# A change to a kernel

A Trainium2 kernel in Tile for eight cores. Each change is traced through the code before it is run; then its result is given, and at the end why.

## The inputs

From the reference program:

~~~python
kernel_name = 'mk_seq_postln_d1_jaxref_r8_6d6125'
~~~

The reference program's inputs, by name, type and shape, before any split over the cores:

~~~text
L0_attn_x: bfloat16 [16, 512, 128]
L0_attn_w_qkv: bfloat16 [384, 128]
L0_attn_w_proj: bfloat16 [128, 128]
L0_attn_q_norm_w: bfloat16 [8]
L0_attn_k_norm_w: bfloat16 [8]
L0_ffn_w_q: bfloat16 [2048, 128]
L0_ffn_keys: bfloat16 [8, 32, 2, 128]
L0_ffn_expert_down: bfloat16 [1024, 128]
L0_ffn_expert_up: bfloat16 [1024, 128]
L0_ffn_norm_w: bfloat16 [128]
~~~

## The kernel

This version passes the check below.

~~~python
import numpy as np
import ml_dtypes
import concourse.bass as bass
import concourse.tile as tile
from concourse import mybir
from concourse.masks import make_identity
F = mybir.dt.float32
B = mybir.dt.bfloat16
I32 = mybir.dt.int32
U16 = mybir.dt.uint16
FR = mybir.dt.float32r
H16 = mybir.dt.float16
A = mybir.AluOpType
ACT = mybir.ActivationFunctionType
AX = mybir.AxisListType.X
SCALE = 8.0 ** -0.5
def input_shard_spec():
    return {"L0_attn_x": (("core_a", "core_b", "hbm"), None, None)}
def _rope_consts():
    freqs = (32.0 ** (-np.arange(0, 8, 2, dtype=np.float32) / 8)).astype(np.float32)
    t = np.arange(512, dtype=np.float32)
    ang = t[:, None] * freqs[None, :]
    c, s = np.cos(ang).astype(np.float32), np.sin(ang).astype(np.float32)
    r8 = np.float32(np.sqrt(8.0))
    cc = np.concatenate([c, c], 1) * r8
    ss = np.concatenate([-s, s], 1) * r8
    tab = np.stack([cc, ss], 1)
    return np.ascontiguousarray(tab.reshape(4, 128, 2, 8).transpose(1, 0, 2, 3)).astype(np.float32)
def _code_consts():
    i6 = (0x4000 | (np.arange(64) << 4)).astype(np.uint16)
    j4 = (0x4000 | np.arange(16)).astype(np.uint16)
    row = np.concatenate([np.repeat(i6, 2), np.repeat(j4, 2)])
    return np.ascontiguousarray(np.broadcast_to(row, (128, 160))).view(ml_dtypes.bfloat16)
def kernel(tc, ins, outs):
    nc = tc.nc
    out = outs[0]
    PS = bass.MemoryType.PSUM
    rope_d = nc.inline_tensor(_rope_consts(), name="rope_tab")
    code_d = nc.inline_tensor(_code_consts(), name="code_tab")
    from contextlib import ExitStack
    with ExitStack() as es:
        const = es.enter_context(tc.tile_pool(name="const", bufs=1))
        work = es.enter_context(tc.tile_pool(name="work", bufs=2))
        pw = es.enter_context(tc.tile_pool(name="pw", bufs=6))
        p_sc = es.enter_context(tc.tile_pool(name="p_sc", bufs=2, space=PS))
        p_av = es.enter_context(tc.tile_pool(name="p_av", bufs=2, space=PS))
        p_w = es.enter_context(tc.tile_pool(name="p_w", bufs=2, space=PS))
        p_m = es.enter_context(tc.tile_pool(name="p_m", bufs=2, space=PS))
        xs = const.tile([128, 2, 4, 128], B, name="xs")
        xin = ins["L0_attn_x"]
        for q in range(4):
            (nc.sync if q % 2 == 0 else nc.scalar).dma_start(
                out=xs[:, :, q, :], in_=xin[:, q * 128:(q + 1) * 128, :].rearrange("b p d -> p b d"))
        wqkv = const.tile([128, 3, 128], B, name="wqkv")
        nc.sync.dma_start(out=wqkv[:], in_=ins["L0_attn_w_qkv"][:, :].rearrange("(a p) d -> p a d", p=128))
        rope = const.tile([128, 4, 2, 8], F, name="rope")
        nc.scalar.dma_start(out=rope[:], in_=rope_d[:, :, :, :])
        qkw = const.tile([128, 2, 8], B, name="qkw")
        nc.scalar.dma_start(out=qkw[:, 0, :], in_=ins["L0_attn_q_norm_w"][:].partition_broadcast(128))
        nc.scalar.dma_start(out=qkw[:, 1, :], in_=ins["L0_attn_k_norm_w"][:].partition_broadcast(128))
        wproj = const.tile([128, 128], B, name="wproj")
        nc.sync.dma_start(out=wproj[:], in_=ins["L0_attn_w_proj"][:, :])
        keys = const.tile([128, 2, 2, 128], B, name="keys")
        kin = ins["L0_ffn_keys"][:, :, :, :].rearrange("(a h) n t d -> (h n) a t d", a=2)
        nc.sync.dma_start(out=keys[:], in_=kin)
        wq = const.tile([128, 16, 128], B, name="wq")
        nc.sync.dma_start(out=wq[:], in_=ins["L0_ffn_w_q"][:, :].rearrange("(c p) d -> p c d", p=128))
        edn = const.tile([128, 8, 128], B, name="edn")
        nc.sync.dma_start(out=edn[:], in_=ins["L0_ffn_expert_down"][:, :].rearrange("(c p) d -> p c d", p=128))
        nwb = const.tile([128, 1], B, name="nwb")
        nc.scalar.dma_start(out=nwb[:], in_=ins["L0_ffn_norm_w"][:].rearrange("(p o) -> p o", o=1))
        code = const.tile([128, 160], B, name="code")
        nc.sync.dma_start(out=code[:], in_=code_d[:, :])
        U2 = const.tile([128, 16, 128], B, name="U2")
        for g in range(2):
            nc.sync.dma_start(out=U2[64 * g:64 * g + 64],
                              in_=ins["L0_ffn_expert_up"][:, :].rearrange("(i j) d -> i j d", j=16))
        ident = const.tile([128, 128], B, name="ident")
        make_identity(nc, ident[:])
        eps = const.tile([128, 4], F, name="eps")
        nc.vector.memset(eps[:, 0:1], 8e-6)
        nc.vector.memset(eps[:, 1:2], 1e-5)
        nc.vector.memset(eps[:, 2:3], 1e-11)
        QB = const.tile([128, 2, 2, 2, 16, 32], H16, name="QB")
        nc.gpsimd.memset(QB[:, :, :, :, :, 24:32], 0.0)
        nc.gpsimd.memset(QB[:, :, :, 1, :, 24:25], 1.0)
        vext = const.tile([128, 2, 4, 16, 18], FR, name="vext")
        ones = const.tile([128, 2], F, name="ones")
        nc.gpsimd.memset(ones[:, 0:1], 1.0)
        nc.gpsimd.memset(ones[:, 1:2], 0.0)
        for k in range(2):
            nc.gpsimd.tensor_copy(vext[:, :, :, :, 8 + 9 * k].rearrange("p a b c -> p (a b c)"), ones[:, k:k + 1].to_broadcast([128, 128]))
        identh = const.tile([128, 128], H16, name="identh")
        nc.gpsimd.tensor_copy(identh[:], ident[:])
        ident32 = const.tile([128, 128], F, name="ident32")
        nc.gpsimd.tensor_copy(ident32[:], ident[:])
        QZ = [const.tile([128, 2, 4, 4, 128], H16, name=f"QZ{i}") for i in range(2)]
        for i in range(2):
            nc.gpsimd.memset(QZ[i][:].rearrange("p a b c d -> p (a b c d)").bitcast(I32), 0)
        pack = const.tile([128, 8, 2, 32], I32, name="pack")
        nc.gpsimd.iota(pack[:, :, 0, :], pattern=[[0, 8], [1, 32]], base=0, channel_multiplier=0)
        nc.gpsimd.iota(pack[:, :, 1, :], pattern=[[0, 8], [1, 32]], base=0, channel_multiplier=0)
        nc.scalar.preload_act_table_set("natural_log_exp_and_others")
        AB = const.tile([128, 4, 2, 2, 8], F, name="AB")
        for i in range(2):
            nc.vector.tensor_tensor(AB[:, :, 0, i, :], rope[:, :, 0, :],
                                    qkw[:, i, :].unsqueeze(1).to_broadcast([128, 4, 8]), A.mult)
            for hf in range(2):
                nc.vector.tensor_tensor(AB[:, :, 1, i, hf * 4:hf * 4 + 4], rope[:, :, 1, hf * 4:hf * 4 + 4],
                                        qkw[:, i, 4 - hf * 4:8 - hf * 4].unsqueeze(1).to_broadcast([128, 4, 4]), A.mult)
        wqkvT = const.tile([128, 3, 128], B, name="wqkvT")
        pt = p_m.tile([128, 3, 128], B, name="ptw", tag="m")
        for a in range(3):
            nc.tensor.transpose(pt[:, a, :], wqkv[:, a, :], ident[:])
        nc.vector.tensor_copy(wqkvT[:], pt[:])
        xT = const.tile([128, 4, 2, 128], B, name="xT")
        KT = const.tile([128, 4, 2, 4, 128], H16, name="KT")
        for q in range(4):
            pt = p_m.tile([128, 2, 128], B, name="ptx", tag="m")
            for b in range(2):
                nc.tensor.transpose(pt[:, b, :], xs[:, b, q, :], ident[:])
            nc.scalar.copy(xT[:, q], pt[:])
        wpT = const.tile([128, 128], F, name="wpT")
        pt = p_m.tile([128, 128], B, name="ptp", tag="m")
        nc.tensor.transpose(pt[:], wproj[:], ident[:])
        nc.scalar.copy(wpT[:], pt[:])
        MH = const.tile([128, 512], B, name="MH")
        ML = const.tile([128, 512], B, name="ML")
        DT = const.tile([128, 16, 64], B, name="DT")
        def weights():
            nw = const.tile([128, 1], F, name="nw")
            nc.vector.tensor_copy(nw[:], nwb[:])
            kT = const.tile([128, 2, 2, 128], B, name="kT")
            pt = p_m.tile([128, 2, 2, 128], B, name="ptk", tag="m")
            for a in range(2):
                for t in range(2):
                    nc.tensor.transpose(pt[:, a, t, :], keys[:, a, t, :], ident[:])
            nc.scalar.copy(kT[:], pt[:])
            pm = p_m.tile([128, 8, 2, 32], F, name="pmM", tag="m")
            for h in range(8):
                for t in range(2):
                    nc.tensor.matmul(pm[:, h, t, :], lhsT=wq[:, 2 * h + t, :],
                                     rhs=kT[:, h // 4, t, (h % 4) * 32:(h % 4) * 32 + 32], start=True, stop=True)
            pmf = pm[:].rearrange("p a b c -> p (a b c)")
            nc.scalar.activation(MH[:], pmf, ACT.Copy, scale=nw[:, 0:1])
            nc.vector.scalar_tensor_tensor(ML[:], pmf, nw[:, 0:1], MH[:], A.mult, A.subtract)
            for hf in range(2):
                pt = p_m.tile([128, 4, 8, 16], B, name="ptd", tag="m")
                for c in range(4):
                    nc.tensor.transpose(pt[:, c].rearrange("p a b -> p (a b)"), edn[:, hf * 4 + c, :], ident[:])
                nc.scalar.activation(DT[:, :, hf * 32:hf * 32 + 32],
                                     pt[:].rearrange("p c i j -> p j (c i)"), ACT.Copy, scale=nw[:, 0:1])
        def rstd(dst, src, bias, scale=1.0):
            nc.scalar.activation(dst, src, ACT.Ln, bias=bias, scale=scale)
        def attn(q):
            t1 = work.tile([128, 2, 2, 16, 2, 4], F, name="t1")
            t2 = work.tile([128, 2, 2, 16, 2, 4], F, name="t2")
            sq = work.tile([128, 2, 256], F, name="sq")
            for b in range(2):
                ps = p_m.tile([128, 384], F, name="psq", tag="m")
                nc.tensor.matmul(ps[:], lhsT=xT[:, q, b, :], rhs=wqkvT[:].rearrange("p a b -> p (a b)"), start=True, stop=True)
                nc.scalar.activation(sq[:, b, :], ps[:, 0:256], ACT.Square)
                qk = ps[:, 0:256].rearrange("p (k h f e) -> p k h f e", k=2, h=16, f=2)
                nc.vector.tensor_tensor(
                    t1[:, b].rearrange("p k h f e -> p k h (f e)"),
                    ps[:, 0:256].rearrange("p (k h e) -> p k h e", k=2, h=16),
                    AB[:, q, 0].unsqueeze(2).to_broadcast([128, 2, 16, 8]), A.mult)
                for hf in range(2):
                    nc.vector.tensor_tensor(
                        t2[:, b, :, :, hf, :], qk[:, :, :, 1 - hf, :],
                        AB[:, q, 1, :, hf * 4:hf * 4 + 4].unsqueeze(2).to_broadcast([128, 2, 16, 4]), A.mult)
                vv = ps[:, 256:384].rearrange("p (h d) -> p h d", h=16)
                nc.scalar.copy(vext[:, b, q, :, 0:8], vv)
                nc.vector.tensor_tensor(vext[:, b, q, :, 9:17], vv, vext[:, b, q, :, 0:8], A.subtract)
            ss = work.tile([128, 64], F, name="ss")
            nc.vector.reduce_sum(ss[:], sq[:].rearrange("p b (h d) -> p (b h) d", d=8), axis=AX)
            rs = work.tile([128, 64], F, name="rs")
            rstd(rs[:], ss[:], eps[:, 0:1])
            nc.scalar.activation(rs[:], rs[:], ACT.Exp, scale=-0.5)
            f3 = lambda t: t[:].rearrange("p b k h f e -> p (b k h) (f e)")
            nc.gpsimd.tensor_tensor(f3(t1), f3(t1), f3(t2), A.add)
            nc.gpsimd.tensor_tensor(f3(t2), f3(t1), rs[:].unsqueeze(2).to_broadcast([128, 64, 8]), A.mult)
            u = f3(t2)
            qb = QB[:, q % 2]
            hi = qb[:, :, :, :, 0:8].rearrange("p b k h e -> p (b k h) e")
            nc.scalar.copy(hi, u)
            for k in range(2):
                nc.gpsimd.tensor_copy(qb[:, :, k, :, 8 + 8 * k:16 + 8 * k], qb[:, :, k, :, 0:8])
                uu = u.rearrange("p (b k h) e -> p b k h e", b=2, k=2)
                nc.vector.tensor_tensor(qb[:, :, k, :, 16 - 8 * k:24 - 8 * k], uu[:, :, k], qb[:, :, k, :, 0:8], A.subtract)
            qz = QZ[q % 2]
            for k in (1, 0):
                pt = p_m.tile([128, 2, 4, 128], H16, name="ptq", tag="m")
                for b in range(2):
                    for c in range(4):
                        nc.tensor.transpose(pt[:, b, c, :], qb[:, b, k, c * 4:c * 4 + 4, :].rearrange("p h e -> p (h e)"), identh[:])
                if k == 1:
                    nc.scalar.copy(KT[:, q], pt[:])
                else:
                    for g in range(4):
                        sl = slice(32 * g, 32 * g + 32)
                        if g % 2:
                            nc.scalar.copy(qz[sl, :, :, g, :], pt[sl])
                        else:
                            nc.vector.tensor_copy(qz[sl, :, :, g, :], pt[sl])
            av = [p_av.tile([128, 16, 18], F, name="av") for b in range(2)]
            first = [True, True]
            for kt in range(q + 1):
                for b in range(2):
                    for c in range(4):
                        sc = p_sc.tile([128, 4, 128], F, name="sc")
                        nc.tensor.matmul(sc[:].rearrange("p g t -> p (g t)"), lhsT=KT[:, kt, b, c, :],
                                         rhs=qz[:, b, c].rearrange("p g t -> p (g t)"), start=True, stop=True)
                        P = pw.tile([128, 4, 128], FR, name="P")
                        nc.scalar.activation(P[:], sc[:], ACT.Exp, scale=SCALE)
                        if kt == q:
                            nc.gpsimd.affine_select(out=P[:], in_=P[:], pattern=[[0, 4], [1, 128]], compare_op=A.is_ge,
                                                    fill=0.0, base=0, channel_multiplier=-1)
                        for g in range(4):
                            h = c * 4 + g
                            nc.tensor.matmul(av[b][:, h, :], lhsT=P[:, g, :], rhs=vext[:, b, kt, h, :],
                                             start=first[b], stop=(kt == q and h == 15), skip_group_check=True)
                            first[b] = False
            on = work.tile([128, 2, 16, 8], F, name="on")
            for b in range(2):
                rd = work.tile([128, 16, 1], F, name="rd")
                nc.vector.reciprocal(rd[:], av[b][:, :, 8:9])
                nc.vector.tensor_copy(on[:, b], av[b][:, :, 9:17])
                nc.vector.tensor_tensor(on[:, b], av[b][:, :, 0:8], on[:, b], A.add)
                nc.vector.tensor_tensor(on[:, b], on[:, b], rd[:].to_broadcast([128, 16, 8]), A.mult)
            pt = p_m.tile([128, 2, 128], F, name="pto", tag="m")
            for b in range(2):
                nc.tensor.transpose(pt[:, b, :], on[:, b].rearrange("p h e -> p (h e)"), ident32[:])
            onT = work.tile([128, 2, 128], F, name="onT")
            nc.scalar.copy(onT[:], pt[:])
            y = p_m.tile([128, 2, 128], F, name="y", tag="m")
            for b in range(2):
                nc.tensor.matmul(y[:, b, :], lhsT=onT[:, b, :], rhs=wpT[:], start=True, stop=False)
                nc.tensor.matmul(y[:, b, :], lhsT=xT[:, q, b, :], rhs=ident[:], start=False, stop=True)
            st = work.tile([128, 2, 6], F, name="st")
            ag = work.tile([128, 2, 2], F, name="ag")
            for b in range(2):
                nc.vector.bn_stats(st[:, b, :], y[:, b, :])
                nc.vector.bn_aggr(ag[:, b, :], st[:, b, :])
            L = work.tile([128, 2, 2], F, name="L")
            rstd(L[:, 0, :], ag[:, :, 1], eps[:, 1:2])
            rstd(L[:, 1, :], ag[:, :, 1], eps[:, 2:3], 1.0 + 1e-6)
            R = work.tile([128, 2, 2], F, name="R")
            nc.scalar.activation(R[:], L[:], ACT.Exp, scale=-0.5)
            NR = work.tile([128, 2, 2], F, name="NR")
            nc.vector.scalar_tensor_tensor(NR[:], ag[:, :, 0].unsqueeze(1).to_broadcast([128, 2, 2]), -1.0, R[:], A.mult, A.mult)
            x2 = work.tile([128, 2, 128], F, name="x2", bufs=4)
            xn = work.tile([128, 2, 128], F, name="xn")
            for b in range(2):
                nc.scalar.activation(xn[:, b, :], y[:, b, :], ACT.Identity, scale=R[:, 1, b:b + 1], bias=NR[:, 1, b:b + 1])
            for b in range(2):
                nc.scalar.activation(x2[:, b, :], y[:, b, :], ACT.Identity, scale=R[:, 0, b:b + 1], bias=NR[:, 0, b:b + 1])
            pt = p_m.tile([128, 2, 128], F, name="ptn", tag="m")
            for b in range(2):
                nc.tensor.transpose(pt[:, b, :], xn[:, b, :], ident32[:])
            xnT = work.tile([128, 2, 2, 128], B, name="xnT", bufs=4)
            nc.scalar.copy(xnT[:, 0], pt[:])
            nc.vector.tensor_tensor(xnT[:, 1], pt[:], xnT[:, 0], A.subtract)
            return x2, xnT
        def ffn(q, x2, xnT):
            Sp = work.tile([128, 2, 8, 2, 32], F, name="Sp")
            top = work.tile([128, 16, 2, 8], F, name="top")
            for b in range(2):
                S = p_m.tile([128, 512], F, name="S", tag="m")
                nc.tensor.matmul(S[:], lhsT=xnT[:, 0, b, :], rhs=MH[:], start=True, stop=False)
                nc.tensor.matmul(S[:], lhsT=xnT[:, 0, b, :], rhs=ML[:], start=False, stop=False)
                nc.tensor.matmul(S[:], lhsT=xnT[:, 1, b, :], rhs=MH[:], start=False, stop=True)
                nc.vector.scalar_tensor_tensor(Sp[:, b].rearrange("p h t n -> p (h t n)").bitcast(I32), S[:].bitcast(I32), -32,
                                               pack[:].rearrange("p h t n -> p (h t n)"), A.bitwise_and, A.bitwise_or)
                for h in range(8):
                    for t in range(2):
                        nc.vector.max(top[:, b * 8 + h, t, :], Sp[:, b, h, t, :])
            tc_ = work.tile([128, 16, 2, 8], I32, name="tcode")
            nc.vector.tensor_scalar(tc_[:, :, 0, :], top[:, :, 0, :].bitcast(I32), 31, 5, A.bitwise_and, A.logical_shift_left)
            nc.vector.tensor_scalar(tc_[:, :, 1, :], top[:, :, 1, :].bitcast(I32), 31, None, A.bitwise_and)
            cand = work.tile([128, 16, 20], F, name="cand")
            ccod = work.tile([128, 16, 20], I32, name="ccod")
            for dst, src in ((cand, top), (ccod, tc_)):
                s1, s2 = src[:, :, 0, :], src[:, :, 1, :]
                nc.gpsimd.tensor_tensor(dst[:, :, 0:8], s1[:, :, 0:1].to_broadcast([128, 16, 8]), s2, A.add)
                nc.gpsimd.tensor_tensor(dst[:, :, 8:12], s1[:, :, 1:2].to_broadcast([128, 16, 4]), s2[:, :, 0:4], A.add)
                nc.gpsimd.tensor_tensor(dst[:, :, 12:16].rearrange("p h (a b) -> p h a b", a=2),
                                        s1[:, :, 2:4].unsqueeze(3).to_broadcast([128, 16, 2, 2]),
                                        s2[:, :, 0:2].unsqueeze(2).to_broadcast([128, 16, 2, 2]), A.add)
                nc.gpsimd.tensor_tensor(dst[:, :, 16:20], s1[:, :, 4:8], s2[:, :, 0:1].to_broadcast([128, 16, 4]), A.add)
            cref = work.tile([128, 16, 1], F, name="cref")
            nc.vector.tensor_tensor(cref[:], cand[:, :, 11:12], cand[:, :, 15:16], A.max)
            nc.gpsimd.tensor_tensor(cand[:], cand[:], cref[:].to_broadcast([128, 16, 20]), A.subtract)
            cp = work.tile([128, 16, 20], F, name="cp")
            nc.vector.scalar_tensor_tensor(cp[:].bitcast(I32), cand[:].bitcast(I32), -1024, ccod[:], A.bitwise_and, A.bitwise_or)
            sel = work.tile([128, 128], F, name="sel")
            for h in range(16):
                nc.vector.max(sel[:, h * 8:h * 8 + 8], cp[:, h, :])
            dec = work.tile([128, 3, 128], B, name="dec")
            lo = sel[:].bitcast(U16).rearrange("p (a b) -> p a b", b=2)[:, :, 0]
            nc.vector.tensor_scalar(dec[:, 0, :].bitcast(U16), lo, 0x3F0, 0x4000, A.bitwise_and, A.bitwise_or)
            nc.vector.tensor_scalar(dec[:, 1, :].bitcast(U16), lo, 0xF, 0x4000, A.bitwise_and, A.bitwise_or)
            nc.vector.tensor_tensor(dec[:, 2, :].rearrange("p (h k) -> p h k", k=8), sel[:].rearrange("p (h k) -> p h k", k=8),
                                    cref[:].to_broadcast([128, 16, 8]), A.add)
            pt = p_m.tile([128, 3, 128], B, name="ptc", tag="m")
            for i in range(3):
                nc.tensor.transpose(pt[:, i, :], dec[:, i, :], ident[:])
            cT = work.tile([128, 3, 128], B, name="cT")
            nc.scalar.activation(cT[:], pt[:], ACT.Relu)
            pair = lambda i, n: cT[:, i, :].rearrange("p (a b) -> p a b", b=2).unsqueeze(2).to_broadcast([128, 64, n, 2])
            O = work.tile([128, 64, 64, 2], B, name="O")
            nc.vector.tensor_tensor(O[:], pair(0, 64),
                                    code[:, 0:128].rearrange("p (i b) -> p i b", b=2).unsqueeze(1).to_broadcast([128, 64, 64, 2]), A.is_equal)
            Bv = work.tile([128, 64, 16, 2], B, name="Bv")
            nc.vector.tensor_tensor(Bv[:], pair(1, 16),
                                    code[:, 128:160].rearrange("p (i b) -> p i b", b=2).unsqueeze(1).to_broadcast([128, 64, 16, 2]), A.is_equal)
            nc.vector.tensor_tensor(Bv[:], Bv[:], pair(2, 16), A.mult)
            Gs = work.tile([128, 16, 2, 64], B, name="Gs")
            for c in range(4):
                pg = p_m.tile([128, 4, 2, 64], F, name="pg", tag="m")
                for jj in range(4):
                    for g in range(2):
                        nc.tensor.matmul(pg[64 * g:64 * g + 64, jj], lhsT=DT[:, c * 4 + jj, :],
                                         rhs=xnT[:, 0, :, 64 * g:64 * g + 64], start=True, stop=True,
                                         tile_position=(0, 64 * g), skip_group_check=True)
                nc.scalar.activation(Gs[:, c * 4:c * 4 + 4], pg[:], ACT.Gelu)
            H = work.tile([128, 16, 2, 64], B, name="H")
            for c in range(2):
                for b in range(2):
                    w = p_w.tile([128, 32, 16], F, name="w")
                    for tt in range(32):
                        for g in range(2):
                            tok = g * 64 + c * 32 + tt
                            nc.tensor.matmul(w[64 * g:64 * g + 64, tt, :], lhsT=O[64 * b:64 * b + 64, tok // 2, :, tok % 2],
                                             rhs=Bv[64 * b:64 * b + 64, tok // 2, :, tok % 2], start=True, stop=True,
                                             tile_position=(64 * b, 64 * g), skip_group_check=True)
                    nc.vector.tensor_tensor(H[:, :, b, c * 32:c * 32 + 32], w[:].rearrange("p t j -> p j t"),
                                            Gs[:, :, b, c * 32:c * 32 + 32], A.mult)
            uo = p_m.tile([128, 2, 128], F, name="uo", tag="m")
            for b in range(2):
                for j in range(16):
                    for g in range(2):
                        nc.tensor.matmul(uo[64 * g:64 * g + 64, b, :], lhsT=H[64 * g:64 * g + 64, j, b, :],
                                         rhs=U2[64 * g:64 * g + 64, j, :], start=(j == 0), stop=(j == 15),
                                         tile_position=(64 * g, 64 * g), skip_group_check=True)
            z = work.tile([128, 2, 128], F, name="z")
            nc.vector.tensor_tensor(z[:], uo[:], x2[:], A.add)
            st = work.tile([128, 2, 6], F, name="st2")
            ag = work.tile([128, 2, 2], F, name="ag2")
            for b in range(2):
                nc.vector.bn_stats(st[:, b, :], z[:, b, :])
                nc.vector.bn_aggr(ag[:, b, :], st[:, b, :])
            R = work.tile([128, 2], F, name="R2")
            rstd(R[:], ag[:, :, 1], eps[:, 1:2])
            nc.scalar.activation(R[:], R[:], ACT.Exp, scale=-0.5)
            ob = work.tile([128, 2, 128], B, name="ob", bufs=4)
            for b in range(2):
                nc.vector.tensor_scalar(ob[:, b, :], z[:, b, :], ag[:, b, 0:1], R[:, b:b + 1], A.subtract, A.mult)
            return ob
        def gather(q, ob):
            every = work.tile([128, 8, 2, 128], B, name="every", bufs=4)
            with tc.collective(replica_groups=[list(range(8))], shared_outs=[every[:]], sems=1) as cc:
                (recv,) = cc.sems
                cc.remote_dma_broadcast_einops(every[:].rearrange("p r b d -> p r (b d)"), ob[:].rearrange("p b d -> p (b d)"),
                                               remote_sem=recv, repeat="R p f -> S p R f")
                cc.wait_inc(recv, 16, acquire=[every[:]])
            nc.sync.dma_start(out=out[:, q * 128:(q + 1) * 128, :].rearrange("c p d -> p c d"),
                              in_=every[:].rearrange("p r b d -> p (r b) d"))
        a = {0: attn(0)}
        weights()
        a[1] = attn(1)
        for q in range(4):
            ob = ffn(q, *a[q])
            if q + 2 < 4:
                a[q + 2] = attn(q + 2)
            gather(q, ob)
~~~

## The check

Each version is built for the chip and then run in the instruction-level simulator with its race detector on. The run must end, and the outputs must be finite and agree with the reference within bounds. A version can fail by a data race, a semaphore race, a deadlock, NaN or inf, wrong values, a read of memory that it has not written, or a refusal by the build. The simulator fills memory that was never written with NaN and refuses most reads of bytes that still belong to an earlier tile. Tile gives a tile its slot at its first write; tiles of one tag take their slots in the order in which the code first writes them, while other ready work may be reordered; a deadlock over slots is found when the kernel is built.

## Change 1, to the kernel above

~~~diff
--- before.py
+++ after.py
@@ -26,6 +26,14 @@
     ss = np.concatenate([-s, s], 1) * r8
     tab = np.stack([cc, ss], 1)
     return np.ascontiguousarray(tab.reshape(4, 128, 2, 8).transpose(1, 0, 2, 3)).astype(np.float32)
+def _comb_consts():
+    m = np.zeros((4, 32, 4, 9), np.float32)
+    for c in range(4):
+        for e in range(8):
+            m[c, e, c, e] = 1.0
+            m[c, 9 + e, c, e] = 1.0
+        m[c, 8, c, 8] = 1.0
+    return m.reshape(128, 36)
 def _code_consts():
     i6 = (0x4000 | (np.arange(64) << 4)).astype(np.uint16)
     j4 = (0x4000 | np.arange(16)).astype(np.uint16)
@@ -36,16 +44,17 @@
     out = outs[0]
     PS = bass.MemoryType.PSUM
     rope_d = nc.inline_tensor(_rope_consts(), name="rope_tab")
+    comb_d = nc.inline_tensor(_comb_consts(), name="comb_tab")
     code_d = nc.inline_tensor(_code_consts(), name="code_tab")
     from contextlib import ExitStack
     with ExitStack() as es:
         const = es.enter_context(tc.tile_pool(name="const", bufs=1))
         work = es.enter_context(tc.tile_pool(name="work", bufs=2))
-        pw = es.enter_context(tc.tile_pool(name="pw", bufs=6))
+        pw = es.enter_context(tc.tile_pool(name="pw", bufs=3))
         p_sc = es.enter_context(tc.tile_pool(name="p_sc", bufs=2, space=PS))
-        p_av = es.enter_context(tc.tile_pool(name="p_av", bufs=2, space=PS))
-        p_w = es.enter_context(tc.tile_pool(name="p_w", bufs=2, space=PS))
-        p_m = es.enter_context(tc.tile_pool(name="p_m", bufs=2, space=PS))
+        p_o = es.enter_context(tc.tile_pool(name="p_o", bufs=1, space=PS))
+        p_m = es.enter_context(tc.tile_pool(name="p_m", bufs=1, space=PS))
+        p_f = es.enter_context(tc.tile_pool(name="p_f", bufs=2, space=PS))
         xs = const.tile([128, 2, 4, 128], B, name="xs")
         xin = ins["L0_attn_x"]
         for q in range(4):
@@ -69,6 +78,8 @@
         nc.sync.dma_start(out=edn[:], in_=ins["L0_ffn_expert_down"][:, :].rearrange("(c p) d -> p c d", p=128))
         nwb = const.tile([128, 1], B, name="nwb")
         nc.scalar.dma_start(out=nwb[:], in_=ins["L0_ffn_norm_w"][:].rearrange("(p o) -> p o", o=1))
+        comb = const.tile([128, 36], F, name="comb")
+        nc.scalar.dma_start(out=comb[:], in_=comb_d[:, :])
         code = const.tile([128, 160], B, name="code")
         nc.sync.dma_start(out=code[:], in_=code_d[:, :])
         U2 = const.tile([128, 16, 128], B, name="U2")
@@ -84,19 +95,17 @@
         QB = const.tile([128, 2, 2, 2, 16, 32], H16, name="QB")
         nc.gpsimd.memset(QB[:, :, :, :, :, 24:32], 0.0)
         nc.gpsimd.memset(QB[:, :, :, 1, :, 24:25], 1.0)
-        vext = const.tile([128, 2, 4, 16, 18], FR, name="vext")
+        vext = const.tile([128, 2, 4, 16, 32], FR, name="vext")
         ones = const.tile([128, 2], F, name="ones")
         nc.gpsimd.memset(ones[:, 0:1], 1.0)
         nc.gpsimd.memset(ones[:, 1:2], 0.0)
-        for k in range(2):
-            nc.gpsimd.tensor_copy(vext[:, :, :, :, 8 + 9 * k].rearrange("p a b c -> p (a b c)"), ones[:, k:k + 1].to_broadcast([128, 128]))
+        vx = vext[:].rearrange("p a b c e -> p (a b c) e")
+        nc.gpsimd.tensor_copy(vx[:, :, 8:9], ones[:, 0:1].unsqueeze(1).to_broadcast([128, 128, 1]))
+        nc.gpsimd.tensor_copy(vx[:, :, 17:32], ones[:, 1:2].unsqueeze(1).to_broadcast([128, 128, 15]))
         identh = const.tile([128, 128], H16, name="identh")
         nc.gpsimd.tensor_copy(identh[:], ident[:])
         ident32 = const.tile([128, 128], F, name="ident32")
         nc.gpsimd.tensor_copy(ident32[:], ident[:])
-        QZ = [const.tile([128, 2, 4, 4, 128], H16, name=f"QZ{i}") for i in range(2)]
-        for i in range(2):
-            nc.gpsimd.memset(QZ[i][:].rearrange("p a b c d -> p (a b c d)").bitcast(I32), 0)
         pack = const.tile([128, 8, 2, 32], I32, name="pack")
         nc.gpsimd.iota(pack[:, :, 0, :], pattern=[[0, 8], [1, 32]], base=0, channel_multiplier=0)
         nc.gpsimd.iota(pack[:, :, 1, :], pattern=[[0, 8], [1, 32]], base=0, channel_multiplier=0)
@@ -152,85 +161,84 @@
                                      pt[:].rearrange("p c i j -> p j (c i)"), ACT.Copy, scale=nw[:, 0:1])
         def rstd(dst, src, bias, scale=1.0):
             nc.scalar.activation(dst, src, ACT.Ln, bias=bias, scale=scale)
-        def attn(q):
-            t1 = work.tile([128, 2, 2, 16, 2, 4], F, name="t1")
-            t2 = work.tile([128, 2, 2, 16, 2, 4], F, name="t2")
+        def front(q):
+            t1 = work.tile([128, 2, 2, 16, 8], F, name="t1")
+            t2 = work.tile([128, 2, 2, 16, 8], F, name="t2")
             sq = work.tile([128, 2, 256], F, name="sq")
-            for b in range(2):
-                ps = p_m.tile([128, 384], F, name="psq", tag="m")
-                nc.tensor.matmul(ps[:], lhsT=xT[:, q, b, :], rhs=wqkvT[:].rearrange("p a b -> p (a b)"), start=True, stop=True)
-                nc.scalar.activation(sq[:, b, :], ps[:, 0:256], ACT.Square)
-                qk = ps[:, 0:256].rearrange("p (k h f e) -> p k h f e", k=2, h=16, f=2)
-                nc.vector.tensor_tensor(
-                    t1[:, b].rearrange("p k h f e -> p k h (f e)"),
-                    ps[:, 0:256].rearrange("p (k h e) -> p k h e", k=2, h=16),
-                    AB[:, q, 0].unsqueeze(2).to_broadcast([128, 2, 16, 8]), A.mult)
-                for hf in range(2):
-                    nc.vector.tensor_tensor(
-                        t2[:, b, :, :, hf, :], qk[:, :, :, 1 - hf, :],
-                        AB[:, q, 1, :, hf * 4:hf * 4 + 4].unsqueeze(2).to_broadcast([128, 2, 16, 4]), A.mult)
-                vv = ps[:, 256:384].rearrange("p (h d) -> p h d", h=16)
-                nc.scalar.copy(vext[:, b, q, :, 0:8], vv)
-                nc.vector.tensor_tensor(vext[:, b, q, :, 9:17], vv, vext[:, b, q, :, 0:8], A.subtract)
+            ps = p_sc.tile([128, 2, 512], F, name="psq", tag="sc")
+            for b in range(2):
+                nc.tensor.matmul(ps[:, b, 0:384], lhsT=xT[:, q, b, :], rhs=wqkvT[:].rearrange("p a b -> p (a b)"), start=True, stop=True)
+            nc.scalar.activation(sq[:], ps[:, :, 0:256], ACT.Square)
+            qk = ps[:, :, 0:256].rearrange("p b (k h e) -> p b k h e", k=2, h=16)
+            bc = lambda ap, n: ap.unsqueeze(1).unsqueeze(3).to_broadcast([128, 2, 2, 16, n])
+            nc.vector.tensor_tensor(t1[:], qk, bc(AB[:, q, 0], 8), A.mult)
+            for hf in range(2):
+                nc.vector.tensor_tensor(t2[:, :, :, :, hf * 4:hf * 4 + 4], qk[:, :, :, :, 4 - hf * 4:8 - hf * 4],
+                                        bc(AB[:, q, 1, :, hf * 4:hf * 4 + 4], 4), A.mult)
+            vv = ps[:, :, 256:384].rearrange("p b (h d) -> p b h d", h=16)
+            nc.scalar.copy(vext[:, :, q, :, 0:8], vv)
             ss = work.tile([128, 64], F, name="ss")
             nc.vector.reduce_sum(ss[:], sq[:].rearrange("p b (h d) -> p (b h) d", d=8), axis=AX)
+            nc.vector.tensor_tensor(vext[:, :, q, :, 9:17], vv, vext[:, :, q, :, 0:8], A.subtract)
             rs = work.tile([128, 64], F, name="rs")
             rstd(rs[:], ss[:], eps[:, 0:1])
             nc.scalar.activation(rs[:], rs[:], ACT.Exp, scale=-0.5)
-            f3 = lambda t: t[:].rearrange("p b k h f e -> p (b k h) (f e)")
+            f3 = lambda t: t[:].rearrange("p b k h e -> p (b k h) e")
             nc.gpsimd.tensor_tensor(f3(t1), f3(t1), f3(t2), A.add)
             nc.gpsimd.tensor_tensor(f3(t2), f3(t1), rs[:].unsqueeze(2).to_broadcast([128, 64, 8]), A.mult)
-            u = f3(t2)
             qb = QB[:, q % 2]
-            hi = qb[:, :, :, :, 0:8].rearrange("p b k h e -> p (b k h) e")
-            nc.scalar.copy(hi, u)
-            for k in range(2):
-                nc.gpsimd.tensor_copy(qb[:, :, k, :, 8 + 8 * k:16 + 8 * k], qb[:, :, k, :, 0:8])
-                uu = u.rearrange("p (b k h) e -> p b k h e", b=2, k=2)
-                nc.vector.tensor_tensor(qb[:, :, k, :, 16 - 8 * k:24 - 8 * k], uu[:, :, k], qb[:, :, k, :, 0:8], A.subtract)
-            qz = QZ[q % 2]
+            pt = p_sc.tile([128, 2, 2, 4, 128], H16, name="ptq", tag="sc")
+            QT = work.tile([128, 2, 4, 128], H16, name="QT")
             for k in (1, 0):
-                pt = p_m.tile([128, 2, 4, 128], H16, name="ptq", tag="m")
+                s0 = 16 if k else 8
+                for f in (0, s0):
+                    (nc.scalar.copy if k else nc.gpsimd.tensor_copy)(qb[:, :, k, :, f:f + 8], t2[:, :, k])
+                nc.vector.tensor_tensor(qb[:, :, k, :, 24 - s0:32 - s0] if k else qb[:, :, k, :, 16:24],
+                                        t2[:, :, k], qb[:, :, k, :, 0:8], A.subtract)
                 for b in range(2):
                     for c in range(4):
-                        nc.tensor.transpose(pt[:, b, c, :], qb[:, b, k, c * 4:c * 4 + 4, :].rearrange("p h e -> p (h e)"), identh[:])
-                if k == 1:
-                    nc.scalar.copy(KT[:, q], pt[:])
-                else:
-                    for g in range(4):
-                        sl = slice(32 * g, 32 * g + 32)
-                        if g % 2:
-                            nc.scalar.copy(qz[sl, :, :, g, :], pt[sl])
-                        else:
-                            nc.vector.tensor_copy(qz[sl, :, :, g, :], pt[sl])
-            av = [p_av.tile([128, 16, 18], F, name="av") for b in range(2)]
-            first = [True, True]
-            for kt in range(q + 1):
-                for b in range(2):
-                    for c in range(4):
-                        sc = p_sc.tile([128, 4, 128], F, name="sc")
-                        nc.tensor.matmul(sc[:].rearrange("p g t -> p (g t)"), lhsT=KT[:, kt, b, c, :],
-                                         rhs=qz[:, b, c].rearrange("p g t -> p (g t)"), start=True, stop=True)
-                        P = pw.tile([128, 4, 128], FR, name="P")
+                        nc.tensor.transpose(pt[:, k, b, c, :], qb[:, b, k, c * 4:c * 4 + 4, :].rearrange("p h e -> p (h e)"), identh[:])
+                nc.scalar.copy(KT[:, q] if k else QT[:], pt[:, k])
+            return QT
+        def units(q, QT):
+            Osb = work.tile([128, 2, 4, 128], F, name="Osb")
+            for b in range(2):
+                O = p_o.tile([128, 4, 128], F, name="O")
+                for kt in range(q + 1):
+                    for gp in range(2):
+                        sc = p_sc.tile([128, 2, 4, 128], F, name="sc", tag="sc")
+                        for c in range(4):
+                            for j in range(2):
+                                r = 32 * (2 * gp + j)
+                                nc.tensor.matmul(sc[:, j, c, :], lhsT=KT[r:r + 32, kt, b, c, :], rhs=QT[r:r + 32, b, c, :],
+                                                 start=True, stop=True, tile_position=(r, 0), skip_group_check=True)
+                        P = pw.tile([128, 2, 4, 128], FR, name="P")
                         nc.scalar.activation(P[:], sc[:], ACT.Exp, scale=SCALE)
                         if kt == q:
-                            nc.gpsimd.affine_select(out=P[:], in_=P[:], pattern=[[0, 4], [1, 128]], compare_op=A.is_ge,
+                            nc.gpsimd.affine_select(out=P[:], in_=P[:], pattern=[[0, 8], [1, 128]], compare_op=A.is_ge,
                                                     fill=0.0, base=0, channel_multiplier=-1)
-                        for g in range(4):
-                            h = c * 4 + g
-                            nc.tensor.matmul(av[b][:, h, :], lhsT=P[:, g, :], rhs=vext[:, b, kt, h, :],
-                                             start=first[b], stop=(kt == q and h == 15), skip_group_check=True)
-                            first[b] = False
-            on = work.tile([128, 2, 16, 8], F, name="on")
-            for b in range(2):
-                rd = work.tile([128, 16, 1], F, name="rd")
-                nc.vector.reciprocal(rd[:], av[b][:, :, 8:9])
-                nc.vector.tensor_copy(on[:, b], av[b][:, :, 9:17])
-                nc.vector.tensor_tensor(on[:, b], av[b][:, :, 0:8], on[:, b], A.add)
-                nc.vector.tensor_tensor(on[:, b], on[:, b], rd[:].to_broadcast([128, 16, 8]), A.mult)
+                        for j in range(2):
+                            g = 2 * gp + j
+                            for c in range(4):
+                                nc.tensor.matmul(O[32 * c:32 * c + 32, g, :], lhsT=vext[:, b, kt, 4 * c + g, :], rhs=P[:, j, c, :],
+                                                 start=(kt == 0 and g == 0), stop=(kt == q and g == 3),
+                                                 tile_position=(0, 32 * c), skip_group_check=True)
+                        yield
+                nc.scalar.copy(Osb[:, b], O[:])
+            pv = p_m.tile([128, 2, 4, 36], F, name="pv", tag="m")
+            for b in range(2):
+                for g in range(4):
+                    nc.tensor.matmul(pv[:, b, g, :], lhsT=Osb[:, b, g, :], rhs=comb[:], start=True, stop=True)
+            pvv = pv[:].rearrange("p b g (c e) -> p (b g) c e", c=4)
+            rd = work.tile([128, 8, 4, 1], F, name="rd")
+            nc.vector.reciprocal(rd[:], pvv[:, :, :, 8:9])
+            on = work.tile([128, 2, 4, 4, 8], F, name="on")
+            for b in range(2):
+                nc.vector.tensor_tensor(on[:, b].rearrange("p c g e -> p g c e"), pvv[:, 4 * b:4 * b + 4, :, 0:8],
+                                        rd[:, 4 * b:4 * b + 4].to_broadcast([128, 4, 4, 8]), A.mult)
             pt = p_m.tile([128, 2, 128], F, name="pto", tag="m")
             for b in range(2):
-                nc.tensor.transpose(pt[:, b, :], on[:, b].rearrange("p h e -> p (h e)"), ident32[:])
+                nc.tensor.transpose(pt[:, b, :], on[:, b].rearrange("p c g e -> p (c g e)"), ident32[:])
             onT = work.tile([128, 2, 128], F, name="onT")
             nc.scalar.copy(onT[:], pt[:])
             y = p_m.tile([128, 2, 128], F, name="y", tag="m")
@@ -243,30 +251,30 @@
                 nc.vector.bn_stats(st[:, b, :], y[:, b, :])
                 nc.vector.bn_aggr(ag[:, b, :], st[:, b, :])
             L = work.tile([128, 2, 2], F, name="L")
-            rstd(L[:, 0, :], ag[:, :, 1], eps[:, 1:2])
-            rstd(L[:, 1, :], ag[:, :, 1], eps[:, 2:3], 1.0 + 1e-6)
+            rstd(L[:, 0, :], ag[:, :, 1], eps[:, 2:3], 1.0 + 1e-6)
+            rstd(L[:, 1, :], ag[:, :, 1], eps[:, 1:2])
             R = work.tile([128, 2, 2], F, name="R")
-            nc.scalar.activation(R[:], L[:], ACT.Exp, scale=-0.5)
-            NR = work.tile([128, 2, 2], F, name="NR")
-            nc.vector.scalar_tensor_tensor(NR[:], ag[:, :, 0].unsqueeze(1).to_broadcast([128, 2, 2]), -1.0, R[:], A.mult, A.mult)
-            x2 = work.tile([128, 2, 128], F, name="x2", bufs=4)
-            xn = work.tile([128, 2, 128], F, name="xn")
-            for b in range(2):
-                nc.scalar.activation(xn[:, b, :], y[:, b, :], ACT.Identity, scale=R[:, 1, b:b + 1], bias=NR[:, 1, b:b + 1])
-            for b in range(2):
-                nc.scalar.activation(x2[:, b, :], y[:, b, :], ACT.Identity, scale=R[:, 0, b:b + 1], bias=NR[:, 0, b:b + 1])
+            nc.scalar.activation(R[:, 0], L[:, 0], ACT.Exp, scale=-0.5)
+            xn = work.tile([128, 2, 128], F, name="xn", bufs=3)
+            for b in range(2):
+                nc.vector.tensor_scalar(xn[:, b, :], y[:, b, :], ag[:, b, 0:1], R[:, 0, b:b + 1], A.subtract, A.mult)
+            nc.gpsimd.tensor_tensor(L[:, 1], L[:, 1], L[:, 0], A.subtract)
+            nc.scalar.activation(R[:, 1], L[:, 1], ACT.Exp, scale=-0.5)
+            x2 = work.tile([128, 2, 128], F, name="x2", bufs=3)
+            nc.gpsimd.tensor_tensor(x2[:], xn[:], R[:, 1].unsqueeze(2).to_broadcast([128, 2, 128]), A.mult)
             pt = p_m.tile([128, 2, 128], F, name="ptn", tag="m")
             for b in range(2):
                 nc.tensor.transpose(pt[:, b, :], xn[:, b, :], ident32[:])
-            xnT = work.tile([128, 2, 2, 128], B, name="xnT", bufs=4)
+            xnT = work.tile([128, 2, 2, 128], B, name="xnT", bufs=3)
             nc.scalar.copy(xnT[:, 0], pt[:])
             nc.vector.tensor_tensor(xnT[:, 1], pt[:], xnT[:, 0], A.subtract)
-            return x2, xnT
-        def ffn(q, x2, xnT):
+            att[q] = (x2, xnT)
+        def ffn(q):
+            x2, xnT = att[q]
             Sp = work.tile([128, 2, 8, 2, 32], F, name="Sp")
             top = work.tile([128, 16, 2, 8], F, name="top")
             for b in range(2):
-                S = p_m.tile([128, 512], F, name="S", tag="m")
+                S = p_f.tile([128, 512], F, name="S", tag="f")
                 nc.tensor.matmul(S[:], lhsT=xnT[:, 0, b, :], rhs=MH[:], start=True, stop=False)
                 nc.tensor.matmul(S[:], lhsT=xnT[:, 0, b, :], rhs=ML[:], start=False, stop=False)
                 nc.tensor.matmul(S[:], lhsT=xnT[:, 1, b, :], rhs=MH[:], start=False, stop=True)
@@ -275,6 +283,7 @@
                 for h in range(8):
                     for t in range(2):
                         nc.vector.max(top[:, b * 8 + h, t, :], Sp[:, b, h, t, :])
+            yield
             tc_ = work.tile([128, 16, 2, 8], I32, name="tcode")
             nc.vector.tensor_scalar(tc_[:, :, 0, :], top[:, :, 0, :].bitcast(I32), 31, 5, A.bitwise_and, A.logical_shift_left)
             nc.vector.tensor_scalar(tc_[:, :, 1, :], top[:, :, 1, :].bitcast(I32), 31, None, A.bitwise_and)
@@ -302,41 +311,52 @@
             nc.vector.tensor_scalar(dec[:, 1, :].bitcast(U16), lo, 0xF, 0x4000, A.bitwise_and, A.bitwise_or)
             nc.vector.tensor_tensor(dec[:, 2, :].rearrange("p (h k) -> p h k", k=8), sel[:].rearrange("p (h k) -> p h k", k=8),
                                     cref[:].to_broadcast([128, 16, 8]), A.add)
-            pt = p_m.tile([128, 3, 128], B, name="ptc", tag="m")
+            pt = p_f.tile([128, 3, 128], B, name="ptc", tag="f")
             for i in range(3):
                 nc.tensor.transpose(pt[:, i, :], dec[:, i, :], ident[:])
             cT = work.tile([128, 3, 128], B, name="cT")
             nc.scalar.activation(cT[:], pt[:], ACT.Relu)
-            pair = lambda i, n: cT[:, i, :].rearrange("p (a b) -> p a b", b=2).unsqueeze(2).to_broadcast([128, 64, n, 2])
-            O = work.tile([128, 64, 64, 2], B, name="O")
-            nc.vector.tensor_tensor(O[:], pair(0, 64),
-                                    code[:, 0:128].rearrange("p (i b) -> p i b", b=2).unsqueeze(1).to_broadcast([128, 64, 64, 2]), A.is_equal)
-            Bv = work.tile([128, 64, 16, 2], B, name="Bv")
-            nc.vector.tensor_tensor(Bv[:], pair(1, 16),
-                                    code[:, 128:160].rearrange("p (i b) -> p i b", b=2).unsqueeze(1).to_broadcast([128, 64, 16, 2]), A.is_equal)
-            nc.vector.tensor_tensor(Bv[:], Bv[:], pair(2, 16), A.mult)
+            yield
+            pair = lambda c, i, n: (cT[:, i, :].rearrange("p (g c a b) -> p c g a b", g=2, c=2, b=2)[:, c]
+                                    .unsqueeze(3).to_broadcast([128, 2, 16, n, 2]))
+            ref = lambda lo, n: (code[:, lo:lo + 2 * n].rearrange("p (i b) -> p i b", b=2)
+                                 .unsqueeze(1).unsqueeze(1).to_broadcast([128, 2, 16, n, 2]))
+            O = work.tile([128, 2, 2, 16, 64, 2], B, name="Oh")
+            Bv = work.tile([128, 2, 2, 16, 16, 2], B, name="Bv")
+            for c in range(2):
+                nc.vector.tensor_tensor(O[:, c], pair(c, 0, 64), ref(0, 64), A.is_equal)
+                nc.vector.tensor_tensor(Bv[:, c], pair(c, 1, 16), ref(128, 16), A.is_equal)
+                nc.vector.tensor_tensor(Bv[:, c], Bv[:, c], pair(c, 2, 16), A.mult)
+                yield
             Gs = work.tile([128, 16, 2, 64], B, name="Gs")
-            for c in range(4):
-                pg = p_m.tile([128, 4, 2, 64], F, name="pg", tag="m")
-                for jj in range(4):
+            pgs = []
+            for c in range(2):
+                pg = p_sc.tile([128, 8, 2, 64], F, name="pg", tag="sc")
+                for jj in range(8):
                     for g in range(2):
-                        nc.tensor.matmul(pg[64 * g:64 * g + 64, jj], lhsT=DT[:, c * 4 + jj, :],
+                        nc.tensor.matmul(pg[64 * g:64 * g + 64, jj], lhsT=DT[:, c * 8 + jj, :],
                                          rhs=xnT[:, 0, :, 64 * g:64 * g + 64], start=True, stop=True,
                                          tile_position=(0, 64 * g), skip_group_check=True)
-                nc.scalar.activation(Gs[:, c * 4:c * 4 + 4], pg[:], ACT.Gelu)
+                pgs.append(pg)
+            with tc.high_priority():
+                for c in range(2):
+                    gi = nc.scalar.activation(Gs[:, c * 8:c * 8 + 8], pgs[c][:], ACT.Gelu)
+                with tc.issue_after(gi.ins):
+                    nc.scalar.preload_act_table_set("natural_log_exp_and_others")
+            yield
             H = work.tile([128, 16, 2, 64], B, name="H")
             for c in range(2):
                 for b in range(2):
-                    w = p_w.tile([128, 32, 16], F, name="w")
+                    w = p_f.tile([128, 32, 16], F, name="w", tag="f")
                     for tt in range(32):
                         for g in range(2):
-                            tok = g * 64 + c * 32 + tt
-                            nc.tensor.matmul(w[64 * g:64 * g + 64, tt, :], lhsT=O[64 * b:64 * b + 64, tok // 2, :, tok % 2],
-                                             rhs=Bv[64 * b:64 * b + 64, tok // 2, :, tok % 2], start=True, stop=True,
+                            nc.tensor.matmul(w[64 * g:64 * g + 64, tt, :], lhsT=O[64 * b:64 * b + 64, c, g, tt // 2, :, tt % 2],
+                                             rhs=Bv[64 * b:64 * b + 64, c, g, tt // 2, :, tt % 2], start=True, stop=True,
                                              tile_position=(64 * b, 64 * g), skip_group_check=True)
                     nc.vector.tensor_tensor(H[:, :, b, c * 32:c * 32 + 32], w[:].rearrange("p t j -> p j t"),
                                             Gs[:, :, b, c * 32:c * 32 + 32], A.mult)
-            uo = p_m.tile([128, 2, 128], F, name="uo", tag="m")
+                    yield
+            uo = p_f.tile([128, 2, 128], F, name="uo", tag="f")
             for b in range(2):
                 for j in range(16):
                     for g in range(2):
@@ -356,9 +376,9 @@
             ob = work.tile([128, 2, 128], B, name="ob", bufs=4)
             for b in range(2):
                 nc.vector.tensor_scalar(ob[:, b, :], z[:, b, :], ag[:, b, 0:1], R[:, b:b + 1], A.subtract, A.mult)
-            return ob
+            gather(q, ob)
         def gather(q, ob):
-            every = work.tile([128, 8, 2, 128], B, name="every", bufs=4)
+            every = work.tile([128, 8, 2, 128], B, name="every", bufs=2)
             with tc.collective(replica_groups=[list(range(8))], shared_outs=[every[:]], sems=1) as cc:
                 (recv,) = cc.sems
                 cc.remote_dma_broadcast_einops(every[:].rearrange("p r b d -> p r (b d)"), ob[:].rearrange("p b d -> p (b d)"),
@@ -366,11 +386,34 @@
                 cc.wait_inc(recv, 16, acquire=[every[:]])
             nc.sync.dma_start(out=out[:, q * 128:(q + 1) * 128, :].rearrange("c p d -> p c d"),
                               in_=every[:].rearrange("p r b d -> p (r b) d"))
-        a = {0: attn(0)}
+        att = {}
+        def run(g, n=None):
+            while n is None or n > 0:
+                if next(g, 1) == 1:
+                    return
+                n = None if n is None else n - 1
+        run(units(0, front(0)))
         weights()
-        a[1] = attn(1)
-        for q in range(4):
-            ob = ffn(q, *a[q])
-            if q + 2 < 4:
-                a[q + 2] = attn(q + 2)
-            gather(q, ob)
+        f = ffn(0)
+        next(f)
+        for q in range(1, 5):
+            u = None
+            if q < 4:
+                u = units(q, front(q))
+            next(f)
+            if u:
+                run(u, 2 * (q + 1))
+            next(f)
+            if u:
+                run(u, 2 * (q + 1))
+            next(f)
+            next(f)
+            if u:
+                run(u)
+                fn = ffn(q)
+                next(f)
+                next(f)
+                next(fn)
+            run(f)
+            if u:
+                f = fn
~~~

### Trace

1. Hunks in order.
- `_comb_consts` and `comb` add a [128, 36] fp32 table, loaded on the scalar queue.
- Pools: `pw` goes from 6 to 3 slots, `p_av` and `p_w` go, and `p_o` (1), `p_m` (1) and `p_f` (2) stand beside `p_sc` (2).
- `vext` widens from 18 to 32 columns per head; `QZ` goes.
- `front` batches both b into `psq` [128,2,512] and puts all transposes into one `ptq`, both on tag `sc`.
- `units` uses row-tiled scores, column-tiled AV with float32r operands, and a `comb` matmul.
- The norm tail derives `x2` from `xn`.
- `ffn` becomes a generator with `O`/`Bv` split by c, `pg` on tag `sc`, and Gelu under high priority. `every` goes to 2 slots.
- The driver interleaves the generators.

2. PSUM space. `psq` is 2·512·4 = 4096 B, `ptq` is 2·2·4·128·2 = 4096 B, and `sc` and `pg` are 4096 B each: 2 banks × 2 slots = 4. `O` takes 1, `p_m` 1 (`pmM` is 2048 B), `p_f` 2. The total is 8 banks, which fits.

3. SBUF space. `vext` gains 7168 B per partition, `comb` 160, `QT` 2×2048, `Osb` 2×4096; `xn`'s third slot adds 1024 and `rd` a little. `QZ` frees 16384, two `every` slots 8192, and `x2`/`xnT` 2048. `P` stays at 12288 B (3×4096 against 6×2048). The net is a decrease of almost 6 KiB, so space closes.

4. Generator counts. `ffn` yields after S (1), `cT` (2), O c=0 (3), O c=1 (4), Gelu (5) and four w tiles (6–9). For q=1, `units` yields 2·2·2 = 8 times and each `run(u, 4)` covers one b. `run(u)` then finishes and sets `att[1]` before `next(fn)` reads it. For q=4, `u` is None and `run(f)` drains from yield 5. Every `next` finds a yield, so no StopIteration escapes.

5. Can slots deadlock? With one `p_m` slot the order is `pv`, `pto`, `y`, `ptn`. The last readers of `y` are the `xn` tensor_scalars, before `ptn`'s transposes; `x2` now reads `xn`. The two `pg` tiles hold both `sc` slots, but only their Gelus are needed to free them, and no `sc` tile is first written between them. In `p_f` the order is ptc, w, w, S, S, w, w, uo, `ptc` consumed by ScalarE and each of the others by VectorE before a later tile needs its slot. No cycle appears.

6. Score matmuls. For gp=0, j=0 writes `sc[:, 0]` from row tile 0 and j=1 writes `sc[:, 1]` from row tile 32. Each j plane is 4·128·4 = 2048 B, one bank. Do two row tiles share a bank? No: gp=1 (rows 64 and 96) lands in the next slot, and reuse of a slot waits for Exp. Values: q holds hi,hi,lo and k holds hi,lo,hi; column 24 is 1 for k and 0 for q. The product is right, and zero rows no longer need `QZ`.

7. AV accumulation. `start=(kt == 0 and g == 0)` fires once per c, clearing only quadrant c of the bank. Columns g=1..3 then find clear bits and overwrite; later kt add. For q=3 the last trip kt=3, g=3 sets stop. The Trainium skill lets different column tiles write one bank on disjoint partitions, so the flags close.

8. AV operand legality. `lhsT=vext[:, b, kt, 4 * c + g, :]` and `rhs=P[:, j, c, :]` are FR, with `tile_position=(0, 32 * c)` and output partitions 32c..32c+31. The earlier FR matmul wrote 128 partitions from partition 0 and carried no tile position. Is a float32r column tile legal? The Trainium skill's PSUM page says float32r matmuls force col_grp=0xf, all four column strips, whereas a tile at 32c needs a one-strip mask. For c=1 the output starts at partition 32, which that forced group does not describe. This stays open as a likely refusal.

9. Combination. `Osb` carries 32 rows per c. `comb` sums rows e and 9+e and keeps row 8 as denominator. Output column c·9+e and `on` ordered (c g e) give head 4c+g, matching `vext`. The zeros in 17:32 and the one in column 8 are written by gpsimd before use; 0:8 and 9:17 come from `front`. No unwritten byte is read.

10. VectorE operand shapes. `bc(AB[:, q, 0], 8)` has shape [128,2,2,16,8] with free steps b 0, k 8, h 0, e 1. None of these merge, so four free dims remain. `pair(c, 0, 64)` has g step 64 over 2, a step 2 over 16, n step 0 over 64 and b step 1: g does not merge with a (16·2 = 32), so four again. The passing tensor_tensor operands have at most three: [128,2,16,8], [128,64,n,2], [128,16,2,2]. Is four encodable? The Trainium skill's page on DVE scalar operands names the layout `s3s3d3_tt` as three 3-D patterns, while partitions are counted separately. Three 3-D patterns cannot hold b, k, h, e. If tensor_tensor takes that layout, the first such line, `nc.vector.tensor_tensor(t1[:], qk, bc(AB[:, q, 0], 8), A.mult)`, is refused. The 4-D layout mentioned for operands in general leaves some doubt.

11. Remaining places. For `x2`, R1 = exp(-0.5(L1-L0)) times `xn` gives the old scale. `affine_select` covers 8·128 = 1024 elements of a contiguous `P`, the causal condition unchanged. The `O`/`Bv` index [c, g, tt//2, tt%2] gives token g·64+c·32+tt. `pg` c covers DT slices 8c..8c+7. `every` with two slots waits on the output DMA of the gather two earlier, tracked locally; the lines that order peers' writes are inside `tc.collective` and are not printed.

12. Weighing. Dataflow, slots and values close. Two operand-form faults remain, both met at build: the four-free-dim tensor_tensor in `front(0)`, traced first, and the float32r column tile in `units(0)`. Neither depends on schedule. The forecast is a refusal by the build, with doubt because the exact builder checks are not printed.

Verdict before the run: the build refuses it (chance of passing: 39 in 100).

### Result

The version passed the check.

## Why change 1 passed

A near version was refused by the build:

~~~text
ValueError: Not enough space for pool "pw" with 12 kb per partition, max_allocated=0 in MemoryType.SB. There was 10.78125 kb per partition left
Pool allocated at kernel.py:65
~~~

From that version to this one:

~~~diff
--- before.py
+++ after.py
@@ -379,5 +379,5 @@
             gather(q, ob)
         def gather(q, ob):
-            every = work.tile([128, 8, 2, 128], B, name="every", bufs=4)
+            every = work.tile([128, 8, 2, 128], B, name="every", bufs=2)
             with tc.collective(replica_groups=[list(range(8))], shared_outs=[every[:]], sems=1) as cc:
                 (recv,) = cc.sems
~~~

The place where it could break most easily is SBUF. The change adds, per partition, 7168 B of `vext`, 160 for `comb` (144 padded), 4096 for `QT`, 8192 for `Osb`, 1024 for a third `xn` slot and 128 for `rd`: 20768 B. It frees 16384 from `QZ`, 2048 from `x2` and `xnT`, and 64 from `NR`. Three `P` slots of 4096 B cost what six of 2048 did. Without a cut in `every` the sum grows by 2272 B.

`every = work.tile([128, 8, 2, 128], B, name="every", bufs=2)` keeps it right. One slot is 8·2·128·2 = 4096 B, so two fewer free 8192 B and the net is 5920 B less.

The near version differs only in `bufs=4`. Its message says pool "pw" needs 12 kb with 10.78125 left, a shortfall of 1248 B; 8192 B closes it, leaving about 6.8 KiB (derived). The rule, that every pool must fit the remaining partition, comes from the message.

Two slots suffice for four gathers: the output DMA reading a slot must finish before reuse. The simulator pass shows no fault there; a chip was not run.

The trace in hindsight. Steps 8 and 10 went wrong. Step 8 turned the PSUM page's note on float32r into a likely refusal of `tile_position=(0, 32 * c)`. That note concerns which partitions a start flag clears, and says the clearing follows the quadrants written, not the forced col_grp; it names no illegality.

Step 10 counted four free dims in `bc(AB[:, q, 0], 8)` correctly, but took `s3s3d3_tt` as this instruction's limit. The SBUF page gives operands in general a 4-D tensor layout with partitions counted apart; the build accepted the four here. How either form behaves on silicon was not run.

Step 3 reached the right total, almost 6 KiB less, but did not say that `bufs=2` alone turns growth of 2272 B into a saving. Step 12 then ranked two unsupported operand rules above it. Both forms it named are in the passing version, and neither was refused there.

To carry over. When a rewrite adds buffers and trims slot counts elsewhere, total the bytes with and without each trim to see which one pays for the change. Do not infer a build refusal from a page's note on a different subject.
